# A change to a kernel

A Trainium2 kernel in raw Bass. Each change is traced through the code before it is run; then its result is given, and at the end why.

## The inputs

The reference program's inputs, by name, type and shape:

~~~text
x: float32 [2, 1024, 256]
cond_1024: float32 [2, 256]
L0_cond_ln1_w: float32 [256]
L0_cond_ln1_b: float32 [256]
L0_cond_ln2_w: float32 [256]
L0_cond_ln2_b: float32 [256]
L0_cond_wq: float32 [256, 256]
L0_cond_bq: float32 [256]
L0_cond_wk: float32 [256, 256]
L0_cond_bk: float32 [256]
L0_cond_wv: float32 [256, 256]
L0_cond_bv: float32 [256]
L0_cond_wo: float32 [256, 256]
L0_cond_bo: float32 [256]
L0_cond_wt_attn: float32 [256, 512]
L0_cond_bt_attn: float32 [512]
L0_cond_wt_ffn: float32 [256, 512]
L0_cond_bt_ffn: float32 [512]
L0_cond_w1: float32 [256, 1024]
L0_cond_b1: float32 [1024]
L0_cond_w2: float32 [1024, 256]
L0_cond_b2: float32 [256]
~~~

## The kernel

This version passes the check below. Parts that the changes do not touch are left out, as marked.

~~~python
from contextlib import ExitStack
import concourse.bass as bass
from concourse import mybir
F32 = mybir.dt.float32
F32R = mybir.dt.float32r
BF16 = mybir.dt.bfloat16
ACT = mybir.ActivationFunctionType
ALU = mybir.AluOpType
AX_X = mybir.AxisListType.X
P = 128
EPS = 1e-5
TERMS = [(0, 0), (0, 1), (1, 0), (0, 2), (2, 0), (1, 1)]
LN_W, LN_B, BT, COND, BQ, BK, B1, B2 = (0, 12), (2, 14), (4, 16), 8, 20, 22, 24, 32
NFIRST, NCOLS = 12, 34
def layer_program(nc, x, cond, ln1_w, ln1_b, ln2_w, ln2_b, wq, bq, wk, bk, wv, bv, wo, bo,
                  wt_attn, bt_attn, wt_ffn, bt_ffn, w1, b1, w2, b2, out):
    B, S, D = x.shape
    F = w1.shape[1]
    H = 16
    HD = D // H
    DC = D // P
    FC = F // P
    NT = B * S // P
    TB = S // P
    HG = 4
    NG = B * H // HG
    VW = HD + 1
    NTERM = len(TERMS)
    KS = NTERM * HD
    SLOTS = 3
    HS = S // 512
    STEPS = HS * TB
    TG = B * S // 512
    SCALE = float(HD) ** -0.5
# ... lines 35 to 37 left out
    with ExitStack() as ctx:
        def sb(name, shape, dt):
            return ctx.enter_context(nc.sbuf_tensor(name, shape, dt))
        def sem(name):
            return ctx.enter_context(nc.semaphore(name))
# ... lines 43 to 47 left out
        wv_sb = sb("wv_sb", [P, DC, D], F32)
        wo_sb = sb("wo_sb", [P, DC, D], F32)
        w1_sb = sb("w1_sb", [P, DC, F], F32)
        w2_sb = sb("w2_sb", [P, FC, D], F32)
        cols = sb("cols", [P, NCOLS], F32)
        bv_wide = sb("bv_wide", [P, B, H, VW], F32)
        bo_all = sb("bo_all", [P, D], F32)
        ident = sb("ident", [P, P], F32)
        ident_bf = sb("ident_bf", [P, P], BF16)
        t_mod = sb("t_mod", [P, 8, B], F32)
        mod_one = sb("mod_one", [P, 2, DC, B], F32)
        mod_mul = sb("mod_mul", [P, 2, DC, B], F32)
        mod_add = sb("mod_add", [P, 2, DC, B], F32)
        bn = sb("bn", [P, NT, 6], F32)
        mean_var = sb("mean_var", [P, NT, 2], F32)
        eps_col = sb("eps_col", [P, 1], F32)
        std = sb("std", [P, NT + 1], F32)
        rstd = sb("rstd", [P, NT], F32)
        rest = sb("rest", [P, 2, 512], F32)
        row_max = sb("row_max", [P, 2, TB], F32)
        neg_max = sb("neg_max", [P, 2, 2, TB], BF16)
        neg_max_t = sb("neg_max_t", [16, HG, P], BF16)
        rsum = sb("rsum", [P, 4 * HG], F32)
        with ExitStack() as first_use:
            def sb1(name, shape, dt):
                return first_use.enter_context(nc.sbuf_tensor(name, shape, dt))
            wt_sb = sb1("wt_sb", [P, 2, DC, 2 * D], F32)
            v_all = sb1("v_all", [P, NG, TB, HG * VW], F32)
            work = sb1("work", [P, 4096], F32)
            parts = sb1("parts", [P, 2 * 3, B * DC * S], BF16)
            stack = sb1("stack", [P, SLOTS * HG * 2, S], BF16)
        w1_low = sb("w1_low", [P, DC, F], F32R)
        w2_low = sb("w2_low", [P, FC, D], F32R)
        sb("unused_of_v_all", [P, 8 * D + NG * TB * HG * VW - 2 * DC * F], F32)
        HID_RING = 4
        hid_full = sb("hid_full", [P, HID_RING, 512], F32)
        mlp_out_t = sb("mlp_out_t", [P, DC, 512], F32)
        sb("unused_of_work", [P, 4096 - (HID_RING + DC) * 512], F32)
        w1_high = sb("w1_high", [P, DC, F], F32R)
        w2_high = sb("w2_high", [P, FC, D], F32R)
        attn_t = sb("attn_t", [P, 2, DC, 512], F32)
        xhat2 = sb("xhat2", [P, 2, 4, D], F32)
        xn2_high = sb("xn2_high", [P, DC, TG * 512], F32R)
        after_slot = {name: sb(name, [P, 8 * 512], F32R) for name in
                      sorted(("hid_high", "hid_low", "xn2_low"),
                             key=lambda n: (NG - 3 + ("xn2_low", "hid_high", "hid_low").index(n)) % SLOTS)}
        hid_high = after_slot["hid_high"][:, :].rearrange("p (f t) -> p f t", f=FC)
        hid_low = after_slot["hid_low"][:, :].rearrange("p (f t) -> p f t", f=FC)
        xn2_low = after_slot["xn2_low"][:, :].rearrange("p (c t) -> p c t", c=DC)
        first_rows, other_rows = rest[0:NFIRST, 0, 0:P], rest[0:NCOLS - NFIRST, 1, 0:P]
        out_t = rest[:, 0, :]
        xn_t = work[:, :].rearrange("p (c t) -> p c t", c=DC)
        probs = work[:, :].rearrange("p (a j q) -> p a j q", a=2, j=HG)
        xhat = attn_sb[:, :, :, :, :].rearrange("p n t o f -> p (n t o f)").rearrange("p (t d) -> p t d", d=D)
        attn_out = attn_sb[:, :, :, :, :]
        psum = ctx.enter_context(nc.psum_tensor("psum", [P, 8, 512], F32))
        ST_BANK, PV_BANK, MISC_BANK = 4, 6, 7
        first_rows_in, other_rows_in = sem("first_rows_in"), sem("other_rows_in")
        wt_in = [sem("wt_attn_in"), sem("wt_ffn_in")]
        x_in = [sem(f"x_in{tg}") for tg in range(TG)]
        wqk_in, wv_in, late_in = sem("wqk_in"), sem("wv_in"), sem("late_in")
        bv_wide_made, bv_in = sem("bv_wide_made"), sem("bv_in")
        ident_made, ones_made, v_ones_made = sem("ident_made"), sem("ones_made"), sem("v_ones_made")
        cols_psum, cols_ready = sem("cols_psum"), sem("cols_ready")
        mod_psum, mod_step = sem("mod_psum"), sem("mod_step")
        stats_step, var_ready, std_ready, rstd_ready = (
            sem("stats_step"), sem("var_ready"), sem("std_ready"), sem("rstd_ready"))
        xhat_ready, xn_ready = sem("xhat_ready"), sem("xn_ready")
        a_psum = sem("a_psum")
        high_ready, rest_ready, mid_ready, parts_ready = (
            sem("high_ready"), sem("rest_ready"), sem("mid_ready"), sem("parts_ready"))
        full_ready = sem("full_ready")
        v_ready = sem("v_ready")
        stack_in = [sem(f"stack_in{j}") for j in range(HG)]
        smax_psum, smax_read, neg_ready = sem("smax_psum"), sem("smax_read"), sem("neg_ready")
        row_max_done, neg_high = sem("row_max_done"), sem("neg_high")
        misc_psum = sem("misc_psum")
        neg_t_ready = sem("neg_t_ready")
        max_row_in = [sem(f"max_row_in{j}") for j in range(HG)]
        st_psum, probs_ready = sem("st_psum"), sem("probs_ready")
        pv_step = sem("pv_step")
        v_group_ready, out_t_ready = sem("v_group_ready"), sem("out_t_ready")
        rsum_ready, attn_ready = sem("rsum_ready"), sem("attn_ready")
        bo_added, w_high_made, w_split = sem("bo_added"), sem("w_high_made"), sem("w_split")
        c_psum = sem("c_psum")
        attn_t_ready, x1_ready = sem("attn_t_ready"), sem("x1_ready")
        stats2_step, var2_ready, std2_ready, rstd2_ready = (
            sem("stats2_step"), sem("var2_ready"), sem("std2_ready"), sem("rstd2_ready"))
        xhat2_ready, xn2_full_ready, xn2_high_ready, xn2_ready = (
            sem("xhat2_ready"), sem("xn2_full_ready"), sem("xn2_high_ready"), sem("xn2_ready"))
        hid_psum, hid_full_ready, hid_high_ready, hid_ready = (
            sem("hid_psum"), sem("hid_full_ready"), sem("hid_high_ready"), sem("hid_ready"))
        mlp_out_psum, mlp_out_t_ready = sem("mlp_out_psum"), sem("mlp_out_t_ready")
        out_psum, out_ready, out_stored = sem("out_psum"), sem("out_ready"), sem("out_stored")
        a_jobs = []
        for b in range(B):
            tgs = range(b * TG // B, (b + 1) * TG // B)
            a_jobs += [("T", b, tg, c) for tg in tgs for c in range(DC)]
            for c in range(DC):
                a_jobs += [(kind, b, tg, c) for tg in tgs for kind in "QK"]
            a_jobs += [("V", b, tg, pair) for tg in tgs for pair in range(2)]
        EARLY = (HG + 1) * TB - 2
        A_RING = 3
        JOBS_BEFORE = 11
        JOB_COST = {"T": 1, "Q": 4, "K": 4, "V": 4}
        def tiles_by(i):
            def cost(jobs):
                return sum(JOB_COST[job[0]] for job in jobs[JOBS_BEFORE:])
            return EARLY * cost(a_jobs[:i]) // cost(a_jobs[:-1])
        def early_tiles(i):
            return range(tiles_by(max(i - 1, 0)), tiles_by(i))
        a_index = {job: i for i, job in enumerate(a_jobs)}
        qk_jobs = [job for job in a_jobs if job[0] in "QK"]
        def jobs(*names):
            return [(name[0], int(name[1]), c) for name in names for c in range(2)]
        A_OF_GROUP_6 = [("A", 2, 0), ("A", 3, 0)]
        c_early = {0: jobs("A0"), 1: jobs("A1"), 2: [("O", 0, 0)], 3: [("O", 0, 1)], 4: [("O", 1, 0)],
                   5: [("O", 1, 1)], 7: A_OF_GROUP_6, 9: [("T", 0, 0)], 10: [("T", 0, 1)],
                   11: [("T", 1, 0)], 12: [("T", 1, 1)]}
        DEV2_STEP = 7
        HIDDEN_STEPS = {13: 0, 14: 1}
        c_middle_a, c_middle_o, c_late = [("A", 2, 1), ("A", 3, 1)], jobs("O2", "O3"), jobs("T2", "T3")
        c_order = [job for step in c_early for job in c_early[step]] + c_middle_a + c_middle_o + c_late
        c_index = {job: i for i, job in enumerate(c_order)}
        def c_bank(kind, tg, c):
            if (kind, tg, c) in A_OF_GROUP_6:
                return tg % 2
            if tg < 2:
                return c
            return (6 if kind == "T" or tg == 3 else 4) + c
        LAST_MAX_STEP = (NG - 1) * STEPS - 4
        def st_bank(tile):
            return (4, 5, 2, 3)[tile % HG] if tile // HG > LAST_MAX_STEP else ST_BANK + tile % 2
        def a_read(i):
            kind, b, tg, c = a_jobs[i]
            if kind == "T":
                return xn_ready, DC * tg + c + 1
            if kind == "V":
                return v_ready, 2 * (2 * tg + c + 1)
            return high_ready if b else rest_ready, qk_jobs.index(a_jobs[i]) + 1
        def c_read(kind, tg, c):
            done = {"A": attn_t_ready, "O": x1_ready, "T": xn2_full_ready}[kind]
            return done, [x for x in c_order if x[0] == kind].index((kind, tg, c)) + 1
        def c_before(job):
            return [x for x in c_order[:c_order.index(job)] if c_bank(*x) == c_bank(*job)][-1:]
        def token_slice(b, c, tg):
            at = (b * DC + c) * S + (tg % (TG // B)) * 512
            return slice(at, at + 512)
        def head_in_stack(slot, j, side, first, size):
            return bass.ds(slot + ((2 * j + side) * S + first), size)
        def slot_of(group):
            return (group % SLOTS) * (HG * 2 * S)
        def misc_use(group, j):
            return j + 1 if group == 0 else HG + 6 * (group - 1) + j + 1 + (j >= 2)
        stack_flat = stack[:, :, :].rearrange("p a t -> p (a t)")
        parts_flat = parts[:, :, :]
        def load_x(engine, tg):
            tiles = slice(4 * tg, 4 * tg + 4)
            engine.dma_start(x_sb[:, tiles, :], x_tiles[:, tiles, :]).then_inc(x_in[tg], 16)
        block = ctx.enter_context(nc.Block())
        @block.sync
        def _(sp):
            def load_rows(rows, at, vec, landed):
                r = vec.rearrange("(r k) -> r k", k=P)
                sp.dma_start(rows[at:at + r.shape[0], :], r).then_inc(landed, 16)
            for at, vec in ((LN_W[0], ln1_w), (LN_B[0], ln1_b), (BT[0], bt_attn)):
                load_rows(first_rows, at, vec, first_rows_in)
            for dst, src in ((wq_sb, wq), (wk_sb, wk)):
                sp.dma_start(dst[:, :, :], src.rearrange("(c k) n -> k c n", k=P)).then_inc(wqk_in, 16)
            for at, vec in ((LN_W[1], ln2_w), (LN_B[1], ln2_b), (BT[1], bt_ffn), (BQ, bq), (BK, bk), (B1, b1), (B2, b2)):
                load_rows(other_rows, at - NFIRST, vec, other_rows_in)
            load_x(sp, 2)
            load_x(sp, 3)
            sp.dma_start(wt_sb[:, 1, :, :], wt_ffn.rearrange("(c k) n -> k c n", k=P)).then_inc(wt_in[1], 16)
            sp.dma_start(wv_sb[:, :, :], wv.rearrange("(c k) n -> k c n", k=P)).then_inc(wv_in, 16)
            sp.wait_ge(bv_wide_made, 1)
            for b in range(B):
                sp.dma_start(bv_wide[:, b, :, 0:HD], bv.rearrange("(h d) -> h d", d=HD).partition_broadcast(P)).then_inc(bv_in, 16)
            for dst, src in ((wo_sb, wo), (w1_sb, w1), (w2_sb, w2)):
                sp.dma_start(dst[:, :, :], src.rearrange("(c k) n -> k c n", k=P)).then_inc(late_in, 16)
            for dst, src in ((bo_all, bo),):
                sp.dma_start(dst[:, :], src.partition_broadcast(P)).then_inc(late_in, 16)
            def load_head(group, pair, odd, j):
                p0 = 64 * odd + 16 * j
                slot = (group % SLOTS) * (HG * 2)
                for t, (a, b) in enumerate(TERMS):
                    src = parts_flat[p0:p0 + HD, a:4 + b:3 + b - a, bass.ds(pair * S, S)]
                    at = slot + 2 * j
                    sp.dma_start(stack[t * HD:(t + 1) * HD, bass.ds(at, 2), :], src).then_inc(stack_in[j], 16)
            def store_max(group, j):
                slot = slot_of(group)
                sp.wait_ge(neg_t_ready, 4 * group + j + 1)
                for part in range(2):
                    sp.dma_start(stack_flat[KS + part:KS + part + 1, head_in_stack(slot, j, 0, 0, S)],
                                 neg_max_t[part * TB:(part + 1) * TB, j, :]).then_inc(max_row_in[j], 16)
            sp.wait_ge(parts_ready, 4)
            for j in range(HG):
                load_head(0, 0, 0, j)
            for j in range(HG):
                sp.wait_ge(stack_in[j], 16 * NTERM)
                load_head(1, 0, 1, j)
                store_max(0, j)
            sp.wait_ge(parts_ready, len(qk_jobs))
            for group in range(2, NG):
                sp.wait_ge(st_psum, (group - 2) * (STEPS * HG) + 1)
# ... lines 253 to 256 left out
            for j in range(HG):
                store_max(NG - 1, j)
            with sp.Fori(0, TG) as tg:
                for pair in range(2):
                    sp.wait_ge(out_ready, 2 + tg * 2 + (pair + 1))
                    sp.dma_start(out_tiles[:, bass.ds(tg * 4 + 2 * pair, 2), :],
                                 x_sb[:, bass.ds(tg * 4 + 2 * pair, 2), :]).then_inc(out_stored, 16)
            sp.wait_ge(out_stored, 16 * 2 * TG)
        @block.gpsimd
        def _(pool):
# ... lines 267 to 280 left out
            def low_part(i):
                kind, b, tg, c = qk_jobs[i]
                side = 3 * (kind == "K")
                pool.wait_ge(mid_ready, i + 1)
                nc.gpsimd.tensor_tensor(parts[:, side + 2, token_slice(b, c, tg)], rest[:, i % 2, :],
                                        parts[:, side + 1, token_slice(b, c, tg)],
                                        ALU.subtract).then_inc(parts_ready, 1)
            def rest_part(i):
                kind, b, tg, c = qk_jobs[i]
                pool.wait_ge(full_ready, i - len(qk_jobs) // B + 1)
                pool.wait_ge(high_ready, i + 1)
                nc.gpsimd.tensor_tensor(rest[:, i % 2, :], rest[:, i % 2, :],
                                        parts[:, 3 * (kind == "K"), token_slice(b, c, tg)],
                                        ALU.subtract).then_inc(rest_ready, 1)
            first_of_1 = len(qk_jobs) // B
            for i in range(first_of_1):
                low_part(i)
            for i in range(first_of_1, len(qk_jobs)):
                rest_part(i)
                if i > first_of_1:
                    low_part(i - 1)
            low_part(len(qk_jobs) - 1)
            bv_groups = bv_wide[:, :, :, :].rearrange("p b h w -> p (b h w)").rearrange("p (n w) -> p n w", n=NG)
            def fill_v(group, half):
                chunks = slice(half * 4, half * 4 + 4)
                nc.gpsimd.tensor_tensor(
                    v_group[:, chunks, :, 0:VW],
                    v_all[:, bass.ds(group, 1), chunks, :].rearrange("p n k (j w) -> p (n k) j w", j=HG),
                    bv_groups[:, bass.ds(group, 1), :].rearrange("p n (j w) -> p n j w", j=HG).broadcast_to([P, 4, HG, VW]),
                    ALU.add).then_inc(v_group_ready, 1)
# ... lines 311 to 318 left out
            def refill_v(group):
                for half in range(2):
                    pool.wait_ge(pv_step, group * STEPS - (4 - 4 * half))
                    fill_v(group, half)
# ... lines 323 to 326 left out
            def split_weight(i, high, low, w):
                nc.gpsimd.tensor_copy(high[:, :, :], w[:, :, :]).then_inc(w_high_made, 1)
                pool.wait_ge(w_high_made, i + 1)
                nc.gpsimd.tensor_tensor(low[:, :, :], w[:, :, :], high[:, :, :], ALU.subtract).then_inc(w_split, 1)
# ... lines 331 to 335 left out
        def _(pe):
# ... lines 337 to 341 left out
            def modulation(which):
                pe.wait_ge(wt_in[which], 16)
                for f in range(4):
                    for c in range(DC):
                        last = nc.tensor.matmul(psum[:, 1 + which, f * B:(f + 1) * B],
                                                wt_sb[:, which, c, f * P:(f + 1) * P],
                                                cols[:, COND + c:COND + c + 3:2],
                                                start=(c == 0), stop=(c == DC - 1))
                last.then_inc(mod_psum, 1)
# ... lines 351 to 354 left out
            def scores_for_max(tile, slot, j, qc, half):
                if half == 0 and tile >= 2:
                    pe.wait_ge(smax_read, tile - 1)
                last = nc.tensor.matmul(
                    psum[:, 2 * (qc % 2) + half, :],
                    stack_flat[0:KS, head_in_stack(slot, j, 0, qc * P, P)],
                    stack_flat[0:KS, head_in_stack(slot, j, 1, half * 512, 512)],
                    start=True, stop=True)
                if half == 1:
                    last.then_inc(smax_psum, 1)
            def turn_max(head, j):
                if head:
                    pe.wait_ge(neg_t_ready, head)
                pe.wait_ge(neg_ready, head + 1)
                nc.tensor.transpose(psum[0:16, MISC_BANK, 0:64].bitcast(BF16),
                                    neg_max[:, j % 2, :, :].rearrange("p a t -> p (a t)"),
                                    ident_bf[:, :]).then_inc(misc_psum, 1)
# ... lines 372 to 385 left out
            def first_maxima(tile):
                head, qc = divmod(tile, TB)
                if qc == 0:
                    pe.wait_ge(stack_in[head % HG], 16 * NTERM * (head // HG + 1))
                for half in range(2):
                    scores_for_max(tile, slot_of(head // HG), head % HG, qc, half)
                if qc == 3 and head:
                    turn_max(head - 1, head - 1)
            pe.wait_ge(ident_made, 3)
            for i, (kind, b, tg, c) in enumerate(a_jobs):
                for tile in early_tiles(i):
                    if tile == 0:
# ... lines 398 to 426 left out
                last.then_inc(a_psum, 1)
            late_tiles = range(early_tiles(len(a_jobs) - 1).stop, (HG + 1) * TB)
            for i in range(len(a_jobs) - A_RING, len(a_jobs)):
                pe.wait_ge(*a_read(i))
            pe.wait_ge(ones_made, SLOTS)
# ... lines 432 to 461 left out
            def three_products(out, w, x, first, last):
                for i, (a, b) in enumerate(((0, 0), (0, 1), (1, 0))):
                    mm = nc.tensor.matmul(out, w[a], x[b], start=first and i == 0, stop=last and i == 2)
                return mm
            def hidden_chunk(tg, f):
                if f >= 4:
                    pe.wait_ge(hid_full_ready, tg * FC + (f - 3))
                tokens, hidden = bass.ds(tg * 512, 512), slice(f * P, (f + 1) * P)
                for k in range(DC):
                    last = three_products(psum[:, f % 4, :], (w1_high[:, k, hidden], w1_low[:, k, hidden]),
                                          (xn2_high[:, k, tokens], xn2_low[:, k, tokens]),
                                          k == 0, k == DC - 1)
                last.then_inc(hid_psum, 1)
            def mlp_output(tg, jobs_between=()):
                for f in range(FC):
                    if f == 2:
                        for job in jobs_between:
                            c_job(*job)
                    pe.wait_ge(hid_ready, tg * FC + (f + 1))
                    for c in range(DC):
                        feats = slice(c * P, (c + 1) * P)
                        last = three_products(psum[:, 4 + c, :], (w2_high[:, f, feats], w2_low[:, f, feats]),
                                              (hid_high[:, f, :], hid_low[:, f, :]), f == 0, f == FC - 1)
                        if f == FC - 1:
                            last.then_inc(mlp_out_psum, 1)
            def mlp_back(tg):
                pe.wait_ge(mlp_out_t_ready, (tg + 1) * DC)
                for pair in range(2):
                    pe.wait_ge(out_ready, tg * 2 + (pair + 1))
                    for t in range(2):
                        for c in range(DC):
                            at = (2 * pair + t) * P
                            last = nc.tensor.transpose(psum[:, 6 + pair, t * D + c * P:t * D + (c + 1) * P],
                                                       mlp_out_t[:, c, at:at + P], ident[:, :])
                    last.then_inc(out_psum, 1)
# ... lines 497 to 504 left out
                    def next_scores(j):
                        if last_of_group and not more:
                            return
                        if last_of_group:
                            pe.wait_ge(max_row_in[j], 32 * (group + 2))
                        scores_for_exp(next_slot if last_of_group else slot, (step + 1) % STEPS, j,
                                       (group * STEPS + step + 1) * HG + j)
                    def max_scores(tile, half):
                        if ahead < NG * HG:
                            scores_for_max(ahead * TB + qc + tile, slot_of(ahead_group), ahead_j, qc + tile, half)
# ... lines 515 to 551 left out
                        last.then_inc(misc_psum, 1)
                    if more:
                        continue
                    if step == 0:
                        pe.wait_ge(smax_read, NG * HG * TB)
                        pe.wait_ge(attn_ready, NG)
                        pe.wait_ge(late_in, 16 * 4)
                    for job in c_early.get(step, ()):
                        if job in A_OF_GROUP_6:
                            pe.wait_ge(attn_ready, 2 * (NG - 1))
                        c_job(*job)
                    if step in HIDDEN_STEPS:
                        pe.wait_ge(xn2_ready, DC * 2)
                        pe.wait_ge(w_split, 2)
                        pe.wait_ge(*c_read("T", 1, HIDDEN_STEPS[step]))
                        hidden_chunk(0, HIDDEN_STEPS[step])
            for group in range(NG):
                group_steps(group)
            hidden_chunk(0, 3)
            pe.wait_ge(attn_ready, 2 * NG)
            for job in c_middle_a + c_middle_o[:2]:
                c_job(*job)
            hidden_chunk(0, 4)
            for job in c_middle_o[2:]:
                c_job(*job)
            for f in range(5, FC):
                hidden_chunk(0, f)
            pe.wait_ge(x1_ready, 2 * 3)
            mlp_output(0, c_late)
            pe.wait_ge(xn2_ready, DC * TG)
            with pe.Fori(1, TG) as tg:
                for f in range(FC):
                    hidden_chunk(tg, f)
                    if f == 1:
                        mlp_back(tg - 1)
                pe.wait_ge(mlp_out_t_ready, tg * DC)
                mlp_output(tg)
            mlp_back(TG - 1)
        @block.scalar
        def _(act):
            load_x(act, 0)
            act.dma_start(first_rows[COND:COND + DC * B, :], cond.rearrange("b (c k) -> (b c) k", k=P)).then_inc(first_rows_in, 16)
            act.dma_start(wt_sb[:, 0, :, :], wt_attn.rearrange("(c k) n -> k c n", k=P)).then_inc(wt_in[0], 16)
            load_x(act, 1)
            def deviation(tg):
                act.wait_ge(var_ready, tg + 1)
                nc.scalar.activation(std[:, 4 * tg:4 * tg + 4], mean_var[:, 4 * tg:4 * tg + 4, 1],
                                     ACT.Sqrt, bias=eps_col[:, 0:1]).then_inc(std_ready, 1)
            def xn_out(tg, c, b):
                i = a_index[("T", b, tg, c)]
                act.wait_ge(a_psum, i + 1)
                nc.scalar.activation(xn_t[:, c, tg * 512:(tg + 1) * 512], psum[:, 4 + i % A_RING, :], ACT.Identity,
                                     bias=mod_add[:, 0, c, b:b + 1],
                                     scale=mod_mul[:, 0, c, b:b + 1]).then_inc(xn_ready, 1)
            def high_part(i):
                kind, b, tg, c = qk_jobs[i]
                at = a_index[qk_jobs[i]]
                act.wait_ge(a_psum, at + 1)
                if i == 0:
                    act.wait_ge(cols_ready, 2)
                col = (BQ if kind == "Q" else BK) + c
                if b:
                    act.wait_ge(parts_ready, i - 1)
                    nc.scalar.activation(rest[:, i % 2, :], psum[:, 4 + at % A_RING, :],
                                         ACT.Identity, bias=cols[:, col:col + 1]).then_inc(full_ready, 1)
                nc.scalar.activation(parts[:, 3 * (kind == "K"), token_slice(b, c, tg)], psum[:, 4 + at % A_RING, :],
                                     ACT.Identity, bias=cols[:, col:col + 1]).then_inc(high_ready, 1)
            def middle_part(i):
                kind, b, tg, c = qk_jobs[i]
                act.wait_ge(rest_ready, i + 1)
                nc.scalar.copy(parts[:, 3 * (kind == "K") + 1, token_slice(b, c, tg)],
                               rest[:, i % 2, :]).then_inc(mid_ready, 1)
            def v_out(b, tg, pair):
                at = a_index[("V", b, tg, pair)]
                act.wait_ge(a_psum, at + 1)
                if b == 0:
                    act.wait_ge(v_ones_made, 1)
                for t in range(2):
                    kc = (4 * tg + 2 * pair + t) % TB
                    dst = v_all[:, b * HG:(b + 1) * HG, kc, :].rearrange("p g (j w) -> p g j w", j=HG)
                    nc.scalar.copy(
                        dst[:, :, :, 0:HD],
                        psum[:, 4 + at % A_RING, t * D:(t + 1) * D].rearrange("p (g j d) -> p g j d", g=HG, j=HG)
                    ).then_inc(v_ready, 1)
            def turned_max(group, j):
                act.wait_ge(misc_psum, misc_use(group, j))
                if group:
                    act.wait_ge(max_row_in[j], 32 * group)
                nc.scalar.copy(neg_max_t[:, j, :], psum[0:16, MISC_BANK, 0:64].bitcast(BF16)).then_inc(neg_t_ready, 1)
            def first_turned(tile):
                if tile % TB == 3 and tile > TB:
                    turned_max(0, tile // TB - 1)
            deviation(0)
            deviation(1)
            act.wait_ge(mod_step, 5)
            for i, (kind, b, tg, c) in enumerate(a_jobs):
                for tile in early_tiles(i):
                    first_turned(tile)
                if kind == "T":
                    xn_out(tg, c, b)
                    if i == 3:
                        deviation(2)
                        deviation(3)
                if kind in "QK":
                    n = qk_jobs.index(a_jobs[i])
                    high_part(n)
                    if n % (len(qk_jobs) // B):
                        middle_part(n - 1)
                if kind == "V" and tg % (TG // B) == 0 and c == 0:
                    middle_part((b + 1) * len(qk_jobs) // B - 1)
                    if b:
                        nc.scalar.activation(std[:, NT:NT + 1], eps_col[:, 0:1], ACT.Exp)
                if kind == "V":
                    v_out(b, tg, c)
            for tile in range(early_tiles(len(a_jobs) - 1).stop, (HG + 1) * TB):
                first_turned(tile)
            def exponentials(tile):
                act.wait_ge(st_psum, tile + 1)
                nc.scalar.activation(probs[:, tile // HG % 2, tile % HG, :], psum[:, st_bank(tile), :], ACT.Exp,
                                     scale=SCALE).then_inc(probs_ready, 1)
            act.wait_ge(a_psum, len(a_jobs))
            def deviation2(b):
                act.wait_ge(var2_ready, 2 * b + 2)
                nc.scalar.activation(std[:, b * TB:(b + 1) * TB], mean_var[:, b * TB:(b + 1) * TB, 1],
                                     ACT.Sqrt, bias=eps_col[:, 0:1]).then_inc(std2_ready, 1)
            for j in range(HG):
                exponentials(j)
            for group in range(NG):
                more = group + 1 < NG
                for step in range(STEPS):
                    for j in range(HG):
                        if step + 1 < STEPS or more:
                            if j == 0 and (group or step):
                                act.wait_ge(pv_step, group * STEPS + step)
                            exponentials((group * STEPS + step + 1) * HG + j)
                        if j == 1 and step % 4 == 1 and more:
                            turned_max(group + 1, step // 4)
                        if j == 1 and step == DEV2_STEP and not more:
                            deviation2(0)
                        if step % TB == TB - 1 and j == 1:
                            half = step // TB
                            act.wait_ge(pv_step, group * STEPS + step + 1)
                            if group or half:
                                act.wait_ge(attn_ready, group * 2 + half)
                            nc.scalar.copy(out_t, psum[:, PV_BANK, :]).then_inc(out_t_ready, 1)
            def c_job(kind, tg, c):
                act.wait_ge(c_psum, c_index[kind, tg, c] + 1)
                src = psum[:, c_bank(kind, tg, c), :]
                if kind == "A":
                    nc.scalar.copy(attn_t[:, tg % 2, c, :], src).then_inc(attn_t_ready, 1)
                else:
                    act.wait_ge(xn2_ready, DC * tg + c - 1)
                    b = tg * B // TG
                    nc.scalar.activation(rest[:, c, :], src, ACT.Identity,
                                         bias=mod_add[:, 1, c, b:b + 1],
                                         scale=mod_mul[:, 1, c, b:b + 1]).then_inc(xn2_full_ready, 1)
            def hidden(tg, first=False, chunks=range(FC)):
                for f in chunks:
                    act.wait_ge(hid_psum, tg * FC + (f + 1))
                    if f >= HID_RING or not first:
                        act.wait_ge(hid_ready, tg * FC + (f + 1 - HID_RING))
                    nc.scalar.activation(hid_full[:, f % HID_RING, :], psum[:, f % 4, :], ACT.Gelu,
                                         bias=cols[:, B1 + f:B1 + f + 1]).then_inc(hid_full_ready, 1)
            def output(tg, first=False):
                for c in range(DC):
                    act.wait_ge(mlp_out_psum, tg * DC + (c + 1))
                    if c == 0 and not first:
                        act.wait_ge(out_psum, tg * 2)
                    nc.scalar.activation(mlp_out_t[:, c, :], psum[:, 4 + c, :], ACT.Identity,
                                         bias=cols[:, B2 + c:B2 + c + 1]).then_inc(mlp_out_t_ready, 1)
            hidden(0, True, range(0, 2))
            for job in c_middle_a:
                c_job(*job)
            hidden(0, True, range(2, 4))
            deviation2(1)
            hidden(0, True, range(4, FC))
            for job in c_late:
                c_job(*job)
            output(0, first=True)
            with act.Fori(1, TG) as tg:
                hidden(tg)
                output(tg)
        @block.vector
        def _(dve):
            nc.vector.memset(eps_col[:, :], EPS).then_inc(stats_step, 1)
            nc.vector.memset(rsum[:, :], 0.0).then_inc(out_ready, 2)
            def stats(tg):
                dve.wait_ge(x_in[tg], 16)
                for t in range(4 * tg, 4 * tg + 4):
                    nc.vector.bn_stats(bn[:, t, :], x_sb[:, t, :]).then_inc(stats_step, 1)
                dve.wait_ge(stats_step, 1 + 4 * (tg + 1))
                for t in range(4 * tg, 4 * tg + 4):
                    last = nc.vector.bn_aggr(mean_var[:, t, :], bn[:, t, :])
                last.then_inc(var_ready, 1)
            def normalise(tg):
                dve.wait_ge(std_ready, tg + 1)
                tiles = slice(4 * tg, 4 * tg + 4)
                nc.vector.reciprocal(rstd[:, tiles], std[:, tiles]).then_inc(rstd_ready, 1)
                dve.wait_ge(rstd_ready, tg + 1)
                for t in range(4 * tg, 4 * tg + 4):
                    nc.vector.tensor_scalar(xhat[:, t, :], x_sb[:, t, :], mean_var[:, t, 0:1],
                                            rstd[:, t:t + 1], ALU.subtract, ALU.mult).then_inc(xhat_ready, 1)
            t_mod_v = t_mod[:, :, :].rearrange("p (l s c) b -> p l s c b", l=2, s=2)
            def modulation(l):
                done = 5 * l
                dve.wait_ge(mod_psum, l + 1)
                dve.wait_ge(cols_ready, l + 1)
                nc.vector.tensor_tensor(t_mod[:, 4 * l:4 * l + 4, :],
                                        psum[:, 1 + l, 0:4 * B].rearrange("p (f b) -> p f b", b=B),
                                        cols[:, BT[l]:BT[l] + 4].unsqueeze(2).broadcast_to([P, 4, B]),
                                        ALU.add).then_inc(mod_step, 1)
                dve.wait_ge(mod_step, done + 1)
                nc.vector.tensor_scalar(mod_one[:, l, :, :], t_mod_v[:, l, 1, :, :], 1.0, None,
                                        ALU.add).then_inc(mod_step, 1)
                dve.wait_ge(mod_step, done + 2)
                for dst, at in ((mod_mul, LN_W[l]), (mod_add, LN_B[l])):
                    nc.vector.tensor_tensor(dst[:, l, :, :], mod_one[:, l, :, :],
                                            cols[:, at:at + DC].unsqueeze(2).broadcast_to([P, DC, B]),
                                            ALU.mult).then_inc(mod_step, 1)
                dve.wait_ge(mod_step, done + 4)
                nc.vector.tensor_tensor(mod_add[:, l, :, :], mod_add[:, l, :, :], t_mod_v[:, l, 0, :, :],
                                        ALU.add).then_inc(mod_step, 1)
            def columns(first, last, bank, n):
                dve.wait_ge(cols_psum, n)
                nc.vector.tensor_copy(cols[:, first:last], psum[:, bank, 0:last - first]).then_inc(cols_ready, 1)
            columns(0, NFIRST, 0, 1)
            stats(0)
            normalise(0)
            modulation(0)
            stats(1)
            normalise(1)
            columns(NFIRST, NCOLS, 3, 2)
            stats(2)
            stats(3)
            normalise(2)
            normalise(3)
            def rest_part(i):
                kind, b, tg, c = qk_jobs[i]
                at = a_index[qk_jobs[i]]
                dve.wait_ge(high_ready, i + 1)
                if i >= 2:
                    dve.wait_ge(parts_ready, i - 1)
                col = (BQ if kind == "Q" else BK) + c
                nc.vector.scalar_tensor_tensor(
                    out=rest[:, i % 2, :], in0=psum[:, 4 + at % A_RING, :], scalar=cols[:, col:col + 1],
                    in1=parts[:, 3 * (kind == "K"), token_slice(b, c, tg)],
                    op0=ALU.add, op1=ALU.subtract).then_inc(rest_ready, 1)
            def tile_max(tile, j, qc):
                dve.wait_ge(smax_psum, tile + 1)
                at = 2 * (qc % 2)
                nc.vector.reduce_max(row_max[:, j % 2, qc:qc + 1],
                                     psum[:, at:at + 2, :].rearrange("p a q -> p (a q)"), AX_X).then_inc(smax_read, 1)
            def negate(head, j):
                dve.wait_ge(smax_read, (head + 1) * TB)
                nc.vector.tensor_scalar(neg_max[:, j % 2, 0, :], row_max[:, j % 2, :], -1.0, None,
                                        ALU.mult).then_inc(neg_high, 1)
                dve.wait_ge(neg_high, head + 1)
                nc.vector.scalar_tensor_tensor(out=neg_max[:, j % 2, 1, :], in0=row_max[:, j % 2, :], scalar=-1.0,
                                               in1=neg_max[:, j % 2, 0, :], op0=ALU.mult,
                                               op1=ALU.subtract).then_inc(neg_ready, 1)
            def first_maxima(tile):
                head, qc = divmod(tile, TB)
                tile_max(tile, head % HG, qc)
                if qc == TB - 1:
                    negate(head, head % HG)
            for i, (kind, b, tg, c) in enumerate(a_jobs):
                for tile in early_tiles(i):
                    if tile == 0:
                        modulation(1)
                    first_maxima(tile)
                if kind in "QK" and b == 0:
                    rest_part(qk_jobs.index(a_jobs[i]))
            for tile in range(early_tiles(len(a_jobs) - 1).stop, (HG + 1) * TB):
                first_maxima(tile)
            def residual(tg):
                for pair in range(2):
                    dve.wait_ge(c_psum, c_index["O", tg, pair] + 1)
                    t = 4 * tg + 2 * pair
                    dve.wait_ge(bo_added, t + 2)
                    nc.vector.tensor_tensor(x_sb[:, t:t + 2, :], psum[:, c_bank("O", tg, pair), :].rearrange("p (t d) -> p t d", d=D),
                                            x_sb[:, t:t + 2, :], ALU.add).then_inc(x1_ready, 1)
                dve.wait_ge(x1_ready, 2 * tg + 2)
                for t in range(4 * tg, 4 * tg + 4):
                    nc.vector.bn_stats(bn[:, t, :], x_sb[:, t, :]).then_inc(stats2_step, 1)
                dve.wait_ge(stats2_step, 4 * tg + 4)
                for t in range(4 * tg, 4 * tg + 4):
                    last = nc.vector.bn_aggr(mean_var[:, t, :], bn[:, t, :])
                last.then_inc(var2_ready, 1)
            def normalise2(b):
                dve.wait_ge(std2_ready, b + 1)
                nc.vector.reciprocal(rstd[:, b * TB:(b + 1) * TB], std[:, b * TB:(b + 1) * TB]).then_inc(rstd2_ready, 1)
                dve.wait_ge(rstd2_ready, b + 1)
                for tg in range(2 * b, 2 * b + 2):
                    if tg >= 2:
                        dve.wait_ge(c_psum, c_index["T", tg - 2, DC - 1] + 1)
                    for t in range(4):
                        at = 4 * tg + t
                        nc.vector.tensor_scalar(xhat2[:, tg % 2, t, :], x_sb[:, at, :], mean_var[:, at, 0:1],
                                                rstd[:, at:at + 1], ALU.subtract, ALU.mult).then_inc(xhat2_ready, 1)
            def split_xn2(tg, c, buffer):
                n, tokens = DC * tg + c, slice(tg * 512, (tg + 1) * 512)
                dve.wait_ge(xn2_full_ready, n + 1)
                nc.vector.tensor_copy(xn2_high[:, c, tokens], rest[:, buffer, :]).then_inc(xn2_high_ready, 1)
                dve.wait_ge(xn2_high_ready, n + 1)
                nc.vector.tensor_tensor(xn2_low[:, c, tokens], rest[:, buffer, :], xn2_high[:, c, tokens],
                                        ALU.subtract).then_inc(xn2_ready, 1)
            def early_c_job(kind, tg, c):
                if kind == "O":
                    if c == 1:
                        residual(tg)
                    if c == 1 and tg == 1:
                        normalise2(0)
                    return
                dve.wait_ge(c_psum, c_index[kind, tg, c] + 1)
                src = psum[:, c_bank(kind, tg, c), :]
                if kind == "A":
                    nc.vector.tensor_copy(attn_t[:, tg % 2, c, :], src).then_inc(attn_t_ready, 1)
                else:
                    if DC * tg + c:
                        dve.wait_ge(xn2_ready, DC * tg + c)
                    nc.vector.tensor_scalar(rest[:, 1, :], src, mod_mul[:, 1, c, 0:1], mod_add[:, 1, c, 0:1],
                                            ALU.mult, ALU.add).then_inc(xn2_full_ready, 1)
                    split_xn2(tg, c, 1)
            for group in range(NG):
                for step in range(STEPS):
                    ahead = (group + 1) * HG + 1 + step // 4
                    qc = (2 * step) % TB
                    if ahead < NG * HG:
                        tile_max(ahead * TB + qc, ahead % HG, qc)
                        tile_max(ahead * TB + qc + 1, ahead % HG, qc + 1)
                        if step % 4 == 3:
                            negate(ahead, ahead % HG)
                    if step % TB == TB - 1:
                        half = step // TB
                        dve.wait_ge(misc_psum, misc_use(group + 1, 2 * half + 1) + 1 if group + 1 < NG
                                    else misc_use(NG, half))
                        sums = psum[:, MISC_BANK, :].rearrange("p (t j w) -> p t j w", t=4, j=HG)
                        rs = rsum[:, :].rearrange("p (t j) -> p t j", t=4)
                        nc.vector.reciprocal(rs, sums[:, :, :, HD]).then_inc(rsum_ready, 1)
                        dve.wait_ge(rsum_ready, group * 2 + half + 1)
                        dst = attn_out[:, group // 2, 4 * half:4 * half + 4, group % 2, :].rearrange(
                            "p t (j d) -> p t j d", j=HG)
                        nc.vector.tensor_tensor(dst, sums[:, :, :, 0:HD],
                                                rs.unsqueeze(3).broadcast_to([P, 4, HG, HD]),
                                                ALU.mult).then_inc(attn_ready, 1)
                    if group + 1 == NG:
                        for job in c_early.get(step, ()):
                            early_c_job(*job)
            def add_output(tg):
                for pair in range(2):
                    dve.wait_ge(out_psum, tg * 2 + (pair + 1))
                    rows_of = x_sb[:, bass.ds(tg * 4 + 2 * pair, 2), :]
                    nc.vector.tensor_tensor(rows_of, psum[:, 6 + pair, :].rearrange("p (t d) -> p t d", d=D),
                                            rows_of, ALU.add).then_inc(out_ready, 1)
            def split_hidden(tg, last_output=False, chunks=range(FC)):
                for f in chunks:
                    dve.wait_ge(hid_full_ready, tg * FC + (f + 1))
                    nc.vector.tensor_copy(hid_high[:, f, :], hid_full[:, f % HID_RING, :]).then_inc(hid_high_ready, 1)
                    dve.wait_ge(hid_high_ready, tg * FC + (f + 1))
                    nc.vector.tensor_tensor(hid_low[:, f, :], hid_full[:, f % HID_RING, :], hid_high[:, f, :],
                                            ALU.subtract).then_inc(hid_ready, 1)
                    if f == 3 and last_output:
                        add_output(tg - 1)
            split_hidden(0, chunks=range(0, 3))
            residual(2)
            split_hidden(0, chunks=range(3, 4))
            residual(3)
            normalise2(1)
            split_hidden(0, chunks=range(4, FC))
            for kind, tg, c in c_late:
                split_xn2(tg, c, c)
            with dve.Fori(1, TG) as tg:
                split_hidden(tg, last_output=True)
            add_output(TG - 1)
_INS = ["x", "cond_1024"] + ["L0_cond_" + n for n in (
    "ln1_w", "ln1_b", "ln2_w", "ln2_b", "wq", "bq", "wk", "bk", "wv", "bv", "wo", "bo",
    "wt_attn", "bt_attn", "wt_ffn", "bt_ffn", "w1", "b1", "w2", "b2")]
def kernel(**inputs):
# ... lines 930 to 934 left out
    for name in _INS:
        a = np.ascontiguousarray(inputs[name])
        arrays["in_" + name] = a
        args.append(nc.dram_tensor("in_" + name, a.shape, mybir.dt.from_np(a.dtype), kind="ExternalInput").ap())
    args.append(nc.dram_tensor("out_dram", arrays["in_x"].shape, F32, kind="ExternalOutput").ap())
# ... lines 940 to 943 left out
~~~

## The check

Each version is built for the chip and then run in the instruction-level simulator with its race detector on. The run must end, and the outputs must be finite and agree with the reference within bounds. A version can fail by a data race, a semaphore race, a deadlock, NaN or inf, wrong values, a read of memory that it has not written, or a refusal by the build. The simulator fills memory that was never written with NaN and refuses most reads of bytes that still belong to an earlier tile.

## Change 1, to the kernel above

~~~diff
--- before.py
+++ after.py
@@ -145,6 +145,8 @@
             a_jobs += [("T", b, tg, c) for tg in tgs for c in range(DC)]
             for c in range(DC):
                 a_jobs += [(kind, b, tg, c) for tg in tgs for kind in "QK"]
+            if b == 0:
+                a_jobs[DC:DC + 4] = a_jobs[2 * DC:2 * DC + 2] + a_jobs[DC:2 * DC]
             a_jobs += [("V", b, tg, pair) for tg in tgs for pair in range(2)]
         EARLY = (HG + 1) * TB - 2
         A_RING = 3
@@ -649,7 +651,7 @@
                     first_turned(tile)
                 if kind == "T":
                     xn_out(tg, c, b)
-                    if i == 3:
+                    if (b, tg, c) == (0, TG // B - 1, DC - 1):
                         deviation(2)
                         deviation(3)
                 if kind in "QK":
@@ -777,14 +779,10 @@
             columns(0, NFIRST, 0, 1)
             stats(0)
             normalise(0)
+            stats(1)
             modulation(0)
-            stats(1)
             normalise(1)
             columns(NFIRST, NCOLS, 3, 2)
-            stats(2)
-            stats(3)
-            normalise(2)
-            normalise(3)
             def rest_part(i):
                 kind, b, tg, c = qk_jobs[i]
                 at = a_index[qk_jobs[i]]
@@ -820,7 +818,12 @@
                         modulation(1)
                     first_maxima(tile)
                 if kind in "QK" and b == 0:
-                    rest_part(qk_jobs.index(a_jobs[i]))
+                    n = qk_jobs.index(a_jobs[i])
+                    rest_part(n)
+                    if n in (1, 2):
+                        stats(n + 1)
+                    if n in (3, 4):
+                        normalise(n - 1)
             for tile in range(early_tiles(len(a_jobs) - 1).stop, (HG + 1) * TB):
                 first_maxima(tile)
             def residual(tg):
~~~

### Trace

1. The diff, hunk by hunk.
 - Job list: for b == 0, `a_jobs[DC:DC + 4]` is permuted. This affects `a_index`, the ring banks 4 + i % 3, `early_tiles`, and the waits built by `a_read`.
 - ScalarE loop: the trigger for `deviation(2)` and `deviation(3)` moves from `i == 3` to the job (T, 0, 1, 1). It touches `var_ready`, `std_ready` and `std`.
 - VectorE prologue: `stats(1)` moves ahead of `modulation(0)`. `stats(2)`, `stats(3)`, `normalise(2)` and `normalise(3)` leave the prologue.
 - VectorE job loop: after `rest_part(n)`, n = 1, 2 run `stats(2)`, `stats(3)`, and n = 3, 4 run `normalise(2)`, `normalise(3)`.

2. Constants. `ident` is square and `LN_W` needs DC columns per vector: LN_W[0] = 0, LN_B[0] = 12 and NFIRST = 12. Those pairs are indexed per layer, so LN_W = (0, 12) and LN_B = (2, 14), which gives DC = 2. The eight `t_mod` columns, split into l=2, s=2, c, agree. `COND` = 8 with DC * B columns up to 12 gives B = 2. `c_order` names tg 0 to 3, so TG = 4 and TG // B = 2.

3. The permutation. For b = 0 the list before the V jobs was T00, T01, T10, T11, Q0c0, K0c0, Q1c0, K1c0, then the c=1 four (digits are tg, then c). The assignment takes `a_jobs[4:6]` = Q0c0, K0c0 and then `a_jobs[2:4]` = T10, T11. The new order is 0 T00, 1 T01, 2 Q0c0, 3 K0c0, 4 T10, 5 T11, 6 Q1c0, 7 K1c0, 8 to 11 the c=1 jobs, 12 to 15 V. The slice lengths match (4 and 4), so no job is lost or doubled.

4. Is any counted wait renumbered wrongly? `qk_jobs` filters Q and K and keeps Q0c0, K0c0, Q1c0, K1c0, and so on, so its indices are unchanged. The T jobs keep their relative order, so `xn_ready` as `DC * tg + c + 1` still counts 1, 2, 3, 4. `tiles_by` ignores the first JOBS_BEFORE = 11 jobs, and job 11 onwards is the same, so the early tiles stay where they were. These closings rest on `a_read` and `tiles_by` as printed.

5. PSUM ring. Consumers use `4 + i % A_RING` or `4 + at % A_RING` through `a_index`, which is built after the permutation. Bank 4 holds i = 0, 3, 6; bank 5 holds 1, 4, 7; bank 6 holds 2, 5, 8. Both sides follow the same list. The TensorE body that waits and multiplies is left out (lines 398 to 426).
 One question remains there. Q0c0 at i = 2 reads `xn_t` for tg 0 and needs `xn_ready` 2. Formerly, at i = 4, a ring wait of the form `a_read(1)` would have supplied exactly that, and now no ring predecessor exists. Whether the left-out body waits on `xn_ready` itself is not shown, so this stays open and is not counted as a fault.

6. Prologue of VectorE. `deviation(0)` and `deviation(1)` run on ScalarE before `act.wait_ge(mod_step, 5)`; they need `var_ready` 1 and 2. `stats(1)` waits only for `x_in[1]` and the statistics semaphore at 1 + 8 = 9: one increment from the memset, four from `stats(0)`, four of its own. Then `modulation(0)` delivers five `mod_step` increments and `normalise(1)` waits for `std_ready` 2. No cycle: `deviation(1)` does not depend on `modulation(0)`. The earlier `stats(1)` can only release it sooner.

7. ScalarE queue after the prologue, in program order:
 - i = 0, 1: `xn_out` for T00, T01.
 - i = 2: `high_part(0)`, which makes `high_ready` 1. n = 0 runs no `middle_part`.
 - i = 3: `high_part(1)`, `high_ready` 2, then `middle_part(0)`, which waits for `rest_ready` 1.
 - i = 4: `xn_out` for T10.
 - i = 5: `xn_out` for T11, then `deviation(2)` and `deviation(3)`, because (b, tg, c) = (0, 1, 1) matches `(0, TG // B - 1, DC - 1)`.
 - i = 6: `high_part(2)`, the only source of `high_ready` 3.

8. VectorE queue in the job loop:
 - i = 2: `rest_part(0)` waits `high_ready` 1.
 - i = 3: `rest_part(1)` waits `high_ready` 2; then `stats(2)` raises `var_ready` to 3.
 - i = 4, 5: T jobs, nothing here; no early tiles this soon.
 - i = 6: `rest_part(2)` waits `high_ready` 3 and `parts_ready` 1; then `stats(3)` would raise `var_ready` to 4.

9. Does `deviation(2)` pass? It waits `var_ready` 3. `stats(2)` follows `rest_part(1)`, which needs `high_ready` 2, issued by ScalarE at i = 3, ahead of i = 5. Yes: this half is ordered properly.

10. Does `deviation(3)` pass? It is `act.wait_ge(var_ready, 4)`. The increments of `var_ready` are one per `stats` call, `last.then_inc(var_ready, 1)`, so 4 needs `stats(3)`. That call stands after `rest_part(2)` on VectorE, whose first line is `dve.wait_ge(high_ready, i + 1)` with i = 2, so 3. Only `high_part` increments `high_ready`, once per job, and `high_part(2)` stands after `deviation(3)` in the ScalarE stream. ScalarE therefore waits for VectorE to pass `rest_part(2)`, and VectorE waits for ScalarE to pass `deviation(3)`.

11. Could anything else break the cycle? Waits sit in each engine's own instruction stream; the architecture page of the Trainium skill gives each engine its own sequencer and program counter, synchronised only through semaphores. The PSUM page calls the ScalarE and VectorE queues strict FIFO, so `high_part(2)` cannot overtake `deviation(3)`. GpSimd's `low_part` raises `parts_ready` only, and no other printed line adds to `high_ready` or `var_ready`. The wait values do not depend on timing: `high_ready` stops at 2 and `var_ready` at 3 on every schedule.

12. The rest of the loop, briefly. `normalise(2)` and `normalise(3)` after n = 3 and 4 need `std_ready` 3 and 4. They would come before the b = 1 T jobs at 16 to 19, which consume their tiles, so the numbering is sound, but this point is never reached. `rest` still shares bytes with `first_rows` and `other_rows`; `columns(NFIRST, NCOLS, 3, 2)` stays ahead of the loop and `high_part(0)` waits `cols_ready` 2, so the first `rest_part` write remains after both row sets are turned.

13. Weighing. The cycle between `deviation(3)` and `rest_part(2)` is certain on every schedule: the pair of waits is `var_ready` >= 4 on ScalarE against `high_ready` >= 3 on VectorE. The possible race of Q0c0 on `xn_t` in step 5 would be met slightly earlier, but it depends on left-out TensorE lines and so ranks second. The forecast is a hang in the first phase, before any output is stored.

Verdict before the run: it deadlocks (chance of passing: 2 in 100).

### Result

The version deadlocked.

~~~text
DeadlockException: Deadlock detected!
simulate(): machine quiescent with 24 timeline(s) still parked — deadlock:
  core 0 I-3988: parked on SemWait { wait: SyncWait { sync_type: semaphore, id: 121, ant_name: Some("var_ready"), wait_mode: sem_ge_imm, wait_value: Some(4), wait_reg: None }, receive_overhead_ns: 8 }
  core 0 I-461: parked on SemWait { wait: SyncWait { sync_type: semaphore, id: 129, ant_name: Some("mid_ready"), wait_mode: sem_ge_imm, wait_value: Some(2), wait_reg: None }, receive_overhead_ns: 35 }
[cut]
~~~

## Trying a fix

Step 10 found this fault: I-3988, parked on `var_ready` at 4, is its `deviation(3)`. I-461, parked on `mid_ready` at 2, is `low_part(1)`, starved behind it. The message is cut afterwards. A repair must place `stats(3)` before `rest_part(2)`; moving both `stats` calls one job earlier does so.

~~~diff
--- before.py
+++ after.py
@@ -821,6 +821,6 @@
                     n = qk_jobs.index(a_jobs[i])
                     rest_part(n)
-                    if n in (1, 2):
-                        stats(n + 1)
+                    if n in (0, 1):
+                        stats(n + 2)
                     if n in (3, 4):
                         normalise(n - 1)
~~~

`stats(2)` and `stats(3)` now need only `high_ready` 1 and 2, both raised before `deviation(2)`, so `var_ready` reaches 4 and `high_part(2)` can follow. `normalise(2)` and `normalise(3)` keep their places, with `std_ready` 4 already reachable. The risk is a hidden race: Q1c0 at i = 6 reads `xn_t` without the former ring wait on `xn_ready` 4, so it likely depends on a wait in left-out lines. Q0c0 evidently ran without complaint, which favours a pass. Chance of passing: 85 in 100.

The patched version passed the check.

The run confirms that `var_ready` reaches 4 and the loop completes in the simulator; the patched version was not run on a chip. The patch cures the fault. It gives up one job of deferral: `rest_part(1)` and `rest_part(2)` now each follow a `stats` call. The sentence that a repair must place `stats(3)` before `rest_part(2)` is too strict: by the printed code, moving `deviation(3)` behind `high_part(2)` would break the cycle too. "need only `high_ready` 1 and 2" is false: `stats` also has `dve.wait_ge(x_in[tg], 16)`. The forecast's Q1c0 remark guesses at left-out lines.

## Why change 1 failed

The rule comes from the code: two in-order streams deadlock when each holds the increment that the other awaits behind its own wait. Before the change, `stats(2)` and `stats(3)` stood in VectorE's prologue, ahead of every `rest_part`, so the statistics needed no result of a Q or K job. The Trainium skill's hang page lists unsatisfiable semaphore waits as a cause of hangs, so a chip would hang too (not run).

The trace in hindsight. The forecast was right, and by the real cause. Steps 7, 8 and 10 decided it, and they hold. Two details are false. Step 1 lists `early_tiles` among the things the permutation affects, while `tiles_by` skips the first 11 jobs and the permutation moves only jobs 2 to 5, so the early tiles stay where they were, as step 4 says. Step 2 first gives `LN_B[0]` as 12, while the code has `LN_B[0]` = 2 and it is `LN_W[1]` that is 12. The pairs that step 2 states next are right, its DC = 2 stands, and the verdict rests on neither slip.

Step 5 left open whether Q0c0 at index 2 waits for `xn_ready` 2, since those TensorE lines are left out. The patched version keeps the same job order and passes, so the simulator found no fault there; for the chip this is not run. The `normalise` placement in step 12, which the patch leaves alone, is cleared by the same pass.

To carry over. When statistics work moves into a loop behind another engine's results, write both instruction streams side by side and check that each wait's last increment does not stand behind a wait on something issued later in the waiting engine's own stream.
